# A change to a kernel

A Trainium2 kernel in raw Bass. Each change is traced through the code before it is run; then its result is given, and at the end why.

## The inputs

From the reference program:

~~~python
kernel_name = 'mk_lm_tower_d2_tok_ids512_r4_09aa1a'
~~~

The reference program's inputs, by name, type and shape:

~~~text
x: int32 [4, 512]
L0_tok_glove_tab: float32 [25000, 75]
L0_tok_fast_tab: float32 [25000, 75]
L0_tok_levy_tab: float32 [25000, 75]
L0_tok_W_glove: float32 [128, 75]
L0_tok_b_glove: float32 [128]
L0_tok_W_fast: float32 [128, 75]
L0_tok_b_fast: float32 [128]
L0_tok_W_levy: float32 [128, 75]
L0_tok_b_levy: float32 [128]
L0_tok_gW1_glove: float32 [10, 75]
L0_tok_gb1_glove: float32 [10]
L0_tok_gW2_glove: float32 [1, 10]
L0_tok_gb2_glove: float32 [1]
L0_tok_gW1_fast: float32 [10, 75]
L0_tok_gb1_fast: float32 [10]
L0_tok_gW2_fast: float32 [1, 10]
L0_tok_gb2_fast: float32 [1]
L0_tok_gW1_levy: float32 [10, 75]
L0_tok_gb1_levy: float32 [10]
L0_tok_gW2_levy: float32 [1, 10]
L0_tok_gb2_levy: float32 [1]
L0_attn_qkv_w: float32 [128, 384]
L0_attn_qkv_b: float32 [384]
L0_attn_ln_g: float32 [128]
L0_attn_ln_b: float32 [128]
L0_attn_out_w: float32 [128, 128]
L0_attn_out_b: float32 [128]
L0_ffn_gfc1_w: float32 [128, 128]
L0_ffn_gfc1_b: float32 [128]
L0_ffn_gfc2_w: float32 [8, 128]
L0_ffn_gfc2_b: float32 [8]
L0_ffn_W1: float32 [512, 128]
L0_ffn_b1: float32 [512]
L0_ffn_W2: float32 [128, 512]
L0_ffn_b2: float32 [128]
L0_ffn_ln_g: float32 [128]
L0_ffn_ln_b: float32 [128]
L0_ffn_tv_W1: float32 [8, 512, 128]
L0_ffn_tv_b1: float32 [8, 512]
L0_ffn_tv_W2: float32 [8, 128, 512]
L0_ffn_tv_b2: float32 [8, 128]
L0_ffn_tv_ln_g: float32 [8, 128]
L0_ffn_tv_ln_b: float32 [8, 128]
L1_attn_gamma: float32 [128]
L1_attn_w_qkv: float32 [128, 1536]
L1_attn_b_qkv: float32 [1536]
L1_attn_w_a: float32 [128, 512]
L1_attn_b_a: float32 [512]
L1_attn_w_out: float32 [512, 128]
L1_attn_b_out: float32 [128]
L1_ffn_gate_w: float32 [128, 8]
L1_ffn_w1: float32 [8, 128, 512]
L1_ffn_b1: float32 [8, 512]
L1_ffn_w2: float32 [8, 512, 128]
L1_ffn_b2: float32 [8, 128]
L1_ffn_ln_g: float32 [128]
L1_ffn_ln_b: float32 [128]
~~~

## The kernel

This version passes the check below. Parts that the changes do not touch are left out, as marked.

~~~python
from contextlib import ExitStack
import concourse.bass as bass
from concourse import mybir
ALU = mybir.AluOpType
ACT = mybir.ActivationFunctionType
F32 = mybir.dt.float32
I32 = mybir.dt.int32
X = mybir.AxisListType.X
HALF_PI = 1.5707963267948966
LN_EXP, TANH_SIN, GELU = "natural_log_exp_and_others", "silu_and_others", "gelu_and_others"
P = 128
B, S, D = 4, 512, 128
T = S // P
# ... lines 14 to 18 left out
FC = FF // P
# ... lines 20 to 25 left out
ROWS = E * CAP + P
XW = D + 1
# ... lines 28 to 42 left out
STEPS = {
# ... lines 44 to 66 left out
    "D.act": ["xT"],
# ... lines 68 to 83 left out
    "F.pool": ["hb"],
# ... lines 85 to 88 left out
    "F.act": ["xT"],
# ... lines 90 to 95 left out
    "G.act": ["o"],
    "S.pe": ["tr"],
    "S.pe2": ["kv"],
    "S.act": ["kt"],
    "S.act2": ["s"],
# ... lines 101 to 112 stand in the diff
    "Z2.dve": ["gt", "nt", "rem", "in", "ej", "er", "ew", "em", "ei", "de", "en", "eb", "eo", "ed", "oi"],
    "R.pe": ["cnt"],
    "Q.pe": ["tr"],
    "Q.act": ["x"],
    "K.dve2": ["y"],
# ... lines 118 to 122 left out
    "Y.dve": ["a0", "a1", "h0", "a2", "a3", "h1"],
}
ORDER = {
    "sp": (
        "V0.0 V1.0 V2.0 V3.0 V4.0 V5.0 V6.0 V7.0 X0.0 X1.0 X2.0 X3.0 X4.0 X5.0 X6.0 X7.0 X8.0 X9.0 X10.0 M0.0 M1.0 "
# ... lines 128 to 136 stand in the diff
        "E2.0 E2.1 E2.3 T3.3 T3.5 T3.7 A3.2 C3.0 C3.2 O3.2 O3.4 D3.3 H3.0 H3.2 H3.4 E3.0 E3.1 E3.3 F0.3 F0.5 F0.7 "
        "F0.15 F0.23 F0.31 F0.13 F0.21 F0.29 F0.37 G0.0 G0.2 G0.4 G0.5 G0.8 G1.0 G1.2 G1.4 G1.5 G1.8 G2.0 G2.2 G2.4 "
        "G2.5 G2.8 G3.0 G3.4 G3.8 I0.3 I0.5 R0.1 F1.3 F1.5 F1.7 F1.15 F1.23 F1.31 F1.13 F1.21 F1.29 F1.37 G4.0 G4.2 "
        "G4.4 G4.5 G4.8 G5.0 G5.2 G5.4 G5.5 G5.8 G6.0 G6.2 G6.4 G6.5 G6.8 G7.0 G7.4 G7.8 I1.3 I1.5 R1.1 F2.3 F2.5 "
        "F2.7 F2.15 F2.23 F2.31 F2.13 F2.21 F2.29 F2.37 G8.0 G8.2 G8.4 G8.5 G8.8 G9.0 G9.2 G9.4 G9.5 G9.8 G10.0 "
        "G10.2 G10.4 G10.5 G10.8 G11.0 G11.4 G11.8 I2.3 I2.5 R2.1 Q0.0 K0.1 K0.3 K1.1 K1.3 K2.1 K2.3 Q1.0 K3.1 K3.3 "
        "K4.1 K4.3 K5.1 K5.3 K6.1 K6.3 Q2.0 K7.1 K7.3 K8.1 K8.3 K9.1 K9.3 K10.1 K10.3 Q3.0 K11.1 K11.3 K12.1 K12.3 "
        "K13.1 K13.3 Q4.0 K14.1 K14.3 K15.1 K15.3 K16.1 K16.3 F3.3 F3.5 F3.7 F3.15 F3.23 F3.31 F3.13 F3.21 F3.29 "
        "F3.37 G12.0 G12.2 G12.4 G12.5 G12.8 G13.0 G13.2 G13.4 G13.5 G13.8 G14.0 G14.2 G14.4 G14.5 G14.8 G15.0 G15.4 "
        "G15.8 I3.3 I3.5 R3.1 Q5.0 K17.1 K17.3 K18.1 K18.3 Q6.0 K19.1 K19.3 K20.1 K20.3 K21.1 K21.3 K22.1 K22.3 Q7.0 "
        "K23.1 K23.3 K24.1 K24.3 K25.1 K25.3 K26.1 K26.3 Q8.0 K27.1 K27.3 K28.1 K28.3 K29.1 K29.3 K30.1 K30.3 Q9.0 "
        "K31.1 K31.3 K32.1 K32.3 K33.1 K33.3 K34.1 K34.3 Q10.0 K35.1 K35.3 K36.1 K36.3 K37.1 K37.3 K38.1 K38.3"),
    "act": (
        "T0.1 T0.4 T0.6 T0.8 A0.5 B0.0 B0.2 B0.4 B0.6 C0.1 O0.1 O0.3 D0.1 D0.4 H0.1 E0.1 E0.2 E0.5 T1.1 T1.4 T1.6 "
# ... lines 151 to 164 stand in the diff
        "B2.5 B2.7 C2.1 C2.3 O2.0 O2.5 D2.0 D2.2 H2.3 H2.5 E2.4 E2.6 T3.0 T3.2 A3.0 A3.4 B3.1 B3.3 B3.5 B3.7 C3.1 "
        "C3.3 O3.0 O3.5 D3.0 D3.2 H3.3 H3.5 E3.4 E3.6 F0.0 F0.2 F0.6 F0.9 F0.17 F0.25 F0.33 F0.11 F0.19 F0.27 F0.35 "
        "F0.14 F0.22 F0.30 F0.38 G0.1 G0.9 G1.1 G1.9 G2.1 G2.9 G3.1 G3.9 I0.0 I0.2 I0.3 I0.6 I0.8 R0.0 R0.2 F1.0 "
        "F1.2 F1.6 F1.9 F1.17 F1.25 F1.33 F1.11 F1.19 F1.27 F1.35 F1.14 F1.22 F1.30 F1.38 G4.1 G4.9 G5.1 G5.9 G6.1 "
        "G6.9 G7.1 G7.9 I1.0 I1.2 I1.3 I1.6 I1.8 R1.0 R1.2 F2.0 F2.2 F2.6 F2.9 F2.17 F2.25 F2.33 F2.11 F2.19 F2.27 "
        "F2.35 F2.14 F2.22 F2.30 F2.38 G8.1 G8.9 G9.1 G9.9 G10.1 G10.9 G11.1 G11.9 I2.0 I2.2 I2.3 I2.6 I2.8 R2.0 "
        "R2.2 Z0.0 Z1.0 K0.0 K0.4 K1.0 K1.4 K2.0 K2.4 K3.0 K3.4 K4.0 K4.4 K5.0 K5.4 K6.0 K6.4 K7.0 K7.4 K8.0 K8.4 "
        "K9.0 K9.4 K10.0 K10.4 K11.0 K11.4 K12.0 K12.4 K13.0 K13.4 K14.0 K14.4 K15.0 K15.4 K16.0 K16.4 F3.0 F3.2 "
        "F3.6 F3.9 F3.17 F3.25 F3.33 F3.11 F3.19 F3.27 F3.35 F3.14 F3.22 F3.30 F3.38 G12.1 G12.9 G13.1 G13.9 G14.1 "
        "G14.9 G15.1 G15.9 I3.0 I3.2 I3.3 I3.6 I3.8 R3.0 R3.2 Z2.0 K17.0 K17.4 K18.0 K18.4 K19.0 K19.4 K20.0 K20.4 "
        "K21.0 K21.4 K22.0 K22.4 K23.0 K23.4 K24.0 K24.4 K25.0 K25.4 K26.0 K26.4 K27.0 K27.4 K28.0 K28.4 K29.0 K29.4 "
        "K30.0 K30.4 K31.0 K31.4 K32.0 K32.4 K33.0 K33.4 K34.0 K34.4 K35.0 K35.4 K36.0 K36.4 K37.0 K37.4 K38.0 K38.4 "
        "Y0.1 Y1.1 Y2.1 Y3.1"),
}
def lm_tower(nc, a, out):
    xs = nc.dram_tensor("dealt", (ROWS, XW), F32, kind="Internal").ap()
    yo = nc.dram_tensor("experts_out", (2 * B * S, D), F32, kind="Internal").ap()
    ctx = ExitStack()
    with ctx:
        def sb(name, shape, dt=F32):
            return ctx.enter_context(nc.sbuf_tensor(name, shape, dt))
# ... lines 186 to 190 left out
        def wait(eng, step, b):
            if b >= 0:
                eng.wait_ge(sem[step.rsplit(".", 1)[0]], count(step, b))
# ... lines 194 to 196 left out
        def did(ins, step, b):
            name = step.rsplit(".", 1)[0]
            emitted[name] = emitted.get(name, 0) + 1
            assert emitted[name] == count(step, b), (step, b, emitted[name])
            ins.then_inc(sem[name], 1)
# ... lines 202 to 226 left out
        ES = TABLES * DIM + TABLES
# ... lines 228 to 233 left out
        eT1 = [take([P, S]) for i in range(2)]
        eT2 = [take([ES - P, S]) for i in range(2)]
# ... lines 236 to 249 left out
        goal = [few("goal%d" % i, [P, 2, T], I32) for i in range(B)]
# ... lines 251 to 259 left out
        before = few("before", [P, B * T + 1, E])
# ... lines 261 to 282 left out
        stat_a = few("stat_a", [P, T, 6])
        mv_a = few("mv_a", [P, T, 2])
# ... lines 285 to 291 left out
        mv_i = few("mv_i", [P, T, 2])
        ve_i = few("ve_i", [P, 2, T])
        rstd_i = few("rstd_i", [P, 2, T])
# ... lines 295 to 307 left out
        xy = [sb("xy%d" % i, [P, 2, T, XW]) for i in range(2)]
# ... lines 309 to 338 left out
        den = few("den", [P, T * HEADS0])
        rden = few("rden", [P, T * HEADS0])
# ... lines 341 to 369 left out
        s1_i = few("s1_i", [P, 2, T])
# ... lines 371 to 398 left out
        eb1 = few("eb1", [P, E, FC])
        eb2 = sb("eb2", [E, D])
        b2e = sb("b2e", [P, E * D])
        rix = few("rix", [P, T, E], mybir.dt.uint32)
        r1 = few("r1", [P, 4, T])
# ... lines 404 to 410 stand in the diff
                "H.b": "H.dve.b2", "E.down": "E.dve.res", "F.tr": "F.act.xT", "G.tr": "S.act.kt",
                "G.qk0": "G.dve.m0", "G.qk1": "G.dve.m1", "G.av": "G.act.o", "G.out": "G.dve2.h",
                "I.tr": "I.act.xT", "I.lg": "I.dve.sub", "R.cnt": "R.dve.rk", "Q.tr": "Q.act.x",
                "K.up": "K.dve2.y"}
        READ.update({"E.up%d" % c: "E.act.ht%d" % c for c in range(FC)})
        READ.update({"F.a%d" % p: "F.acte.e%d" % p for p in range(PAIRS)})
        READ.update({"F.v%d" % t: "F.dvev.v%d" % t for t in range(T)})
        READ.update({"F.q%d" % p: "F.dveq.q%d" % p for p in range(PAIRS)})
        READ.update({"F.k%d" % p: "F.dveq.k%d" % p for p in range(PAIRS)})
        READ.update({"A.qkv%d" % t: "A.dve.qkv%d" % t for t in range(T)})
        GROUPS = {("T", 3): ["tr1", "tr2"], ("T", 5): ["xT"], ("T", 7): ["h"],
                  ("A", 2): ["qkv%d" % t for t in range(T)],
# ... lines 423 to 442 left out
        def room(pe, g, b):
            at, last = place[g, b]
            if last:
                wait(pe, READ[last[0]], state(last[1]) if last[0] == "G.tr" else last[1])
# ... lines 447 to 450 left out
        def of(g, b):
            return place[g, b][0]
# ... lines 453 to 476 left out
        s_deal = [ctx.enter_context(nc.semaphore("s_deal%d" % b)) for b in range(B)]
# ... lines 478 to 489 left out
        def _(sp):
            sp.dma_start(idx[:], a["idx"]).then_inc(s_idx, 16)
            for dst, src in ((gw1, a["gw1"]), (gw2, a["gw2"]), (gb2, row("gb2", TABLES)),
                             (wtok1, a["wtok"][0:P, :]), (wtok2, a["wtok"][P:ES, :]), (lnr, a["lnr"])):
                sp.dma_start(dst[:], src).then_inc(s_wtok, 16)
            for dst, src in ((wqkv0, a["wqkv0"]), (bqkv0, row("bqkv0", 3 * D)), (wo0, a["wo0"]),
                             (bo0, row("bo0", D)), (lngb0, a["lngb0"])):
                sp.dma_start(dst[:], src).then_inc(s_w0, 16)
            for dst, src in ((g1t, a["g1t"]), (g2r, a["g2r"]), (gcol, a["gcol"]), (w1t, a["w1t"]), (w2t, a["w2t"]),
                             (b1t, a["b1t"]), (b2w, row("b2", D)), (sel, a["sel"])):
                sp.dma_start(dst[:], src).then_inc(s_w1, 16)
            sp.wait_ge(s_gather[1], 16 * T)
            sp.wait_ge(s_const, 4)
            for dst, src in ((tvb2[0:P:J, :], a["tvb2"]), (tvb1[0:P:J, :], a["tvb1"]), (tv1, a["tv1"]), (tv2, a["tv2"])):
                sp.dma_start(dst[:], src).then_inc(s_w1, 16)
            for dst, src in ((wq, a["wq"]), (wo1, a["wo1"]), (bq1, a["bq1"]), (bv1, row("bv1", HEADS1 * HD1)),
                             (bo1, row("bo1", D)), (gam, a["gam"]), (causal, a["causal"])):
                sp.dma_start(dst[:], src).then_inc(s_w2, 16)
            for dst, src in ((gate, a["gate"]), (lngb1, a["lngb1"]), (eb1, a["eb1"]), (eb2, a["eb2"]), (rank, a["rank"]), (ids, a["ids"]),
                             (b2e, a["eb2"].rearrange("e d -> (e d)").rearrange("(o n) -> o n", o=1).to_broadcast([P, E * D]))):
                sp.dma_start(dst[:], src).then_inc(s_w3, 16)
# ... lines 511 to 516 left out
            def section_X(q, ph):
                f, j, m = BATCHES[q]
                for b in range(PHASES[f - 1][0] + 1 if f else 0, PHASES[f][0] + 1):
                    sp.wait_ge(s_deal[b], 16 * 2 * T)
# ... lines 521 to 523 left out
                else:
                    wait(sp, "T.peh.h", B - 1)
                for t in range(j, j + m):
                    at = sp.value_load(off[f][0:1, t:t + 1], min_val=0, max_val=E * CAP)
                    sp.dma_start(tiles(f, t, 1)[:, 0, :], xs[bass.ds(at, P), :]).then_inc(s_xg[q], 16)
# ... lines 529 to 559 left out
        def _(pool):
            def gather(b):
                for t in range(T):
                    pool.indirect_dma_start(
                        e_in[b][:, t, :], None, a["tables"],
                        bass.IndirectOffsetOnAxis(ap=idx[:, b * T + t:b * T + t + 1], axis=0)).then_inc(s_gather[b], 16)
# ... lines 566 to 599 left out
                gather(b)
                if b == B - 1:
                    pool.memset(ones, 1.0).then_inc(s_qz, 1)
            def section_A(b, ph):
                i = b % 2
                if ph == 3:
                    if b == 0:
                        pool.wait_ge(s_banks, 2)
                    wait(pool, "A.dve.st3", b)
                    hb = h[:, b * T:(b + 1) * T, :]
                    did(pool.tensor_tensor(hb, hb, bo0[:].unsqueeze(1).to_broadcast([P, T, D]), ALU.add), "A.pool.hb", b)
            def section_B(b, ph):
                i = b % 2
                if ph == 5:
                    wait(pool, "B.act.kabs", b)
                    wait(pool, "B.act.sq", b)
                    did(pool.tensor_tensor(amp[:, :, D:], kab[:], sq[:, :, D:], ALU.mult), "B.pool.k3", b)
            def section_D(b, ph):
                i = b % 2
                hb = h[:, b * T:(b + 1) * T, :]
                if ph == 3:
                    pool.wait_ge(s_lnb, 1)
                    wait(pool, "D.dve.x3", b)
                    did(pool.tensor_tensor(hb, hb, lnw[:, 1, :].unsqueeze(1).to_broadcast([P, T, D]), ALU.add),
                        "D.pool.hb", b)
            def section_H(b, ph):
                i = b % 2
                hb = h[:, b * T:(b + 1) * T, :]
# ... lines 628 to 631 left out
            def section_F(b, ph):
                i = b % 2
                hb = h[:, b * T:(b + 1) * T, :]
                if ph == 3:
                    if b == 0:
                        pool.wait_ge(s_w2, 16 * 7)
                    wait(pool, "F.dve.x3", b)
                    did(pool.tensor_tensor(hb, hb, bo1[:].unsqueeze(1).to_broadcast([P, T, D]), ALU.add), "F.pool.hb", b)
            def section_I(b, ph):
                i = b % 2
                if ph == 1:
# ... lines 643 to 658 stand in the diff
                at = tiles(f, j, 1)[:, 0, :]
                pool.indirect_dma_start(
                    yo, bass.IndirectOffsetOnAxis(ap=at[:, D:XW].bitcast(I32), axis=0), at[:, 0:D], None,
                    bounds_check=2 * B * S - 1, oob_is_err=False).then_inc(s_yo[BATCH_OF[n]], 16)
            each("pool", {"L": section_L, "A": section_A, "B": section_B, "D": section_D, "H": section_H,
                         "F": section_F, "I": section_I, "R": section_R, "W": section_W})
        @block.tensor
        def _(pe):
# ... lines 667 to 681 left out
            def section_T(b, ph):
                i = b % 2
                if ph == 3:
                    p1 = room(pe, "T.tr1", b)
# ... lines 686 to 688 left out
                    did(last, "T.pe.tr1", b)
                    p2 = room(pe, "T.tr2", b)
# ... lines 691 to 693 left out
                if ph == 5:
                    p3 = room(pe, "T.xT", b)
                    wait(pe, "T.act.eT1", b)
                    pe.matmul(p3[:], wtok1[:], eT1[i][:], start=True, stop=False)
                    wait(pe, "T.act.eT2", b)
                    did(pe.matmul(p3[:], wtok2[:], eT2[i][:], start=False, stop=True), "T.pe.xT", b)
                if ph == 7:
                    p3 = room(pe, "T.h", b)
                    wait(pe, "T.act.xT", b)
# ... lines 703 to 705 left out
            def section_A(b, ph):
                i = b % 2
                if ph == 2:
                    if b == 0:
                        pe.wait_ge(s_made, 1)
                    for t in range(T):
                        p = room(pe, "A.qkv%d" % t, b)
                        wait(pe, "T.act.xT", b)
# ... lines 714 to 760 left out
            def section_D(b, ph):
                i = b % 2
                if ph == 3:
                    p = room(pe, "D.tr", b)
                    wait(pe, "D.dve.x3", b)
# ... lines 766 to 768 left out
            def section_H(b, ph):
                i = b % 2
                if ph == 0:
# ... lines 772 to 774 left out
                    wait(pe, "D.act.xT", b)
# ... lines 776 to 808 left out
            def section_F(b, ph):
                i = b % 2
                if ph == 3:
                    p = room(pe, "F.tr", b)
                    wait(pe, "F.dve.x3", b)
# ... lines 814 to 816 left out
                if ph == 5:
                    if b == 0:
                        pe.wait_ge(s_w2, 16 * 7)
                    for t in range(T):
                        p = room(pe, "F.v%d" % t, b)
                        wait(pe, "F.act.xT", b)
                        did(pe.matmul(p[:], xT_f[:, t * P:(t + 1) * P], wq[:, 2 * 512:3 * 512], start=True, stop=True),
                            "F.pev.v%d" % t, b)
                if ph >= 7:
                    j = (ph - 7) // 8
                    if (ph - 7) % 8 == 0:
# ... lines 828 to 830 left out
                        wait(pe, "F.act.xT", b)
                        did(pe.matmul(p[:], wq[:, 3 * 512 + j * P:3 * 512 + (j + 1) * P], xT_f[:], start=True, stop=True),
                            "F.pea.a%d" % j, b)
                    if (ph - 7) % 8 == 6:
                        for at, name in enumerate("qk"):
                            p = room(pe, "F.%s%d" % (name, j), b)
                            wait(pe, "F.act.xT", b)
# ... lines 838 to 890 left out
            def section_I(b, ph):
# ... lines 892 to 897 left out
                if ph == 5:
                    p = room(pe, "I.lg", b)
                    wait(pe, "I.act.xT", b)
# ... lines 901 to 942 left out
        def _(act):
# ... lines 944 to 948 left out
            def inverse_root(name, b, variance, bias, logs, roots):
                tables(LN_EXP)
                wait(act, "%s.dve.%s" % (name, "var" if name == "F" else "mv3"), b)
                did(act.activation(logs, variance, ACT.Ln, bias=bias), "%s.actr.ln" % name, b)
                wait(act, "%s.actr.ln" % name, b)
                did(act.activation(roots, logs, ACT.Exp, scale=-0.5), "%s.actr.rstd" % name, b)
            tables(LN_EXP)
            act.wait_ge(s_w0, 16 * 5)
            act.activation(wide[:], wo0[:], ACT.Copy, scale=lngb0[:, 0:1]).then_inc(s_raw, 1)
# ... lines 958 to 961 left out
            def section_T(b, ph):
                i = b % 2
                if ph == 1:
                    tables(LN_EXP)
                    wait(act, "T.dve.sub", b)
                    did(act.activation(lg[i][:, 3], lg[i][:, 2], ACT.Exp), "T.act.exp", b)
                if ph == 4:
                    wait(act, "T.pe.tr1", b)
                    wait(act, "T.pe.xT", b - 2)
                    did(act.activation(eT1[i][:], of("T.tr1", b)[:], ACT.Copy), "T.act.eT1", b)
                    wait(act, "T.pe.tr2", b)
                    did(act.activation(eT2[i][:], of("T.tr2", b)[0:ES - P, :], ACT.Copy), "T.act.eT2", b)
                if ph == 6:
                    wait(act, "T.pe.xT", b)
                    wait(act, "A.pe.qkv3", b - 1)
                    wait(act, "T.peh.h", b - 1)
                    did(act.activation(xT_a[:], of("T.xT", b)[:], ACT.Copy), "T.act.xT", b)
                if ph == 8:
                    wait(act, "T.peh.h", b)
                    did(act.activation(h[:, b * T:(b + 1) * T, :].rearrange("p t c -> p (t c)"), of("T.h", b)[:], ACT.Copy),
                        "T.acth.h", b)
            def section_A(b, ph):
                if ph == 5:
                    act.wait_ge(s_eps, 1)
                    inverse_root("A", b, mv_a[:, :, 1], eps[:], ve_a[:], rstd_a[:])
            def section_B(b, ph):
                qk = qkv[:, :, 0:2 * D]
                if ph == 0:
                    wait(act, "A.dve.qkv3", b)
                    wait(act, "B.dve.fc", b - 1)
                    did(act.activation(sq[:], qk, ACT.Square), "B.act.sq", b)
                if ph == 2:
# ... lines 994 to 997 left out
                    did(act.activation(n2[:, 2], n2[:, 1], ACT.Exp, scale=-0.5), "B.act.rn", b)
                    did(act.activation(n2[:, 3], n2[:, 1], ACT.Exp, scale=0.5), "B.act.qn", b)
                    wait(act, "B.act.qn", b)
                    wait(act, "B.dve.t1", b - 1)
                    did(act.activation(tq[:], n2[:, 3].rearrange("p (t g) -> p t g", g=16)[:, :, 0:HEADS0], ACT.Exp,
                                       scale=2.0), "B.act.tq", b)
                if ph == 4:
# ... lines 1005 to 1011 left out
                    did(act.activation(lnu[:], lnu[:], ACT.Ln, bias=tiny[:]), "B.act.lnu", b)
# ... lines 1013 to 1060 left out
            def section_F(b, ph):
                if ph == 1:
                    inverse_root("F", b, ve_f[:], 0.0, low[:], rstd_f[:])
                if ph == 4:
                    if b == 0:
                        act.wait_ge(s_w2, 16 * 7)
                        act.activation(gam2[:], gam[:], ACT.Copy, scale=float(D) ** 0.5).then_inc(s_gam, 1)
                        act.activation(nba[:], bq1[:, 2, :], ACT.Copy, scale=-1.0).then_inc(s_gam, 1)
# ... lines 1069 to 1073 left out
                if ph >= 7:
                    j, step = (ph - 7) // 8, (ph - 7) % 8
                    if step == 1:
# ... lines 1077 to 1081 left out
                        did(act.activation(la[:, j, :], of("F.a%d" % j, b)[:], ACT.Exp, scale=-1.0, bias=nba[:, j:j + 1]),
                            "F.acte.e%d" % j, b)
                    if step == 3:
                        tables(LN_EXP)
                        wait(act, "F.dvee.e%d" % j, b)
                        did(act.activation(la[:, j, :], la[:, j, :], ACT.Ln, bias=one[:]), "F.actl.l%d" % j, b)
                    if step == 5:
                        tables(LN_EXP)
                        wait(act, "F.dves.cut%d" % j, b)
                        did(act.activation(lb[:, j, :], lb[:, j, :], ACT.Exp, scale=-1.0), "F.actc.cum%d" % j, b)
                        did(act.activation(la[:, j, :], la[:, j, :], ACT.Exp), "F.actc.inv%d" % j, b)
            def section_G(n, ph):
                k, c = n % 2, n % T
                if ph == 3 and c < T - 1:
                    if n == 0:
                        wait(act, "T.peh.h", B - 1)
                    wait(act, "S.pe.tr", state(n))
                    wait(act, "S.pe2.kv", state(n) - 2)
                    did(act.activation(kt[state(n) % 2][:].rearrange("p a b -> p (a b)"), of("G.tr", n)[:], ACT.Copy),
                        "S.act.kt", state(n))
                if ph == 6:
                    wait(act, "G.pe2.av", n)
                    wait(act, "G.pe3.out", n - 2)
                    did(act.activation(oc[k][:].rearrange("p a b -> p (a b)"), of("G.av", n)[:], ACT.Copy), "G.act.o", n)
                if ph == 7 and c < T - 1:
                    wait(act, "S.pe2.kv", state(n))
                    wait(act, "G.pe2.av", n - 1)
                    did(act.activation(ss[k][:].rearrange("p a b -> p (a b)"), bank[7][:], ACT.Copy, scale=HD1 ** -0.5),
                        "S.act2.s", state(n))
            def section_I(b, ph):
                if ph == 4:
                    if b == 0:
                        act.wait_ge(s_w3, 16 * 7)
                    wait(act, "I.pe.tr", b)
# ... lines 1116 to 1121 stand in the diff
                    did(act.activation(rt[:, 1], rt[:, 0], ACT.Exp), "I.act.exp", b)
            def section_Q(q, ph):
                g, j0, m = BATCHES[q]
                if ph == 1:
                    wait(act, "Q.pe.tr", q)
                    did(act.activation(tiles(g, j0, m)[:, :, 0:D],
                                       of("Q.tr", q)[:, 0:m * P].rearrange("p (j d) -> p j d", j=m),
                                       ACT.Identity, bias=lngb1[:, 1:2], scale=lngb1[:, 0:1]), "Q.act.x", q)
            def section_K(n, ph):
                g, j = OF_TILE[n]
                if ph == 2:
# ... lines 1133 to 1139 left out
                    for c in range(FC):
                        last = act.activation(hid[n % DEEP][:, c * P:(c + 1) * P], of("K.up", n)[:, c * P:(c + 1) * P], ACT.Gelu,
                                              bias=eb1[:].rearrange("p e c -> p (e c)")[:, bass.ds(e * FC + c, 1)])
                    did(last, "K.act.ht", n)
            def section_Y(b, ph):
                wait(act, "R.dve.w", b)
                for t in range(T):
                    if t % 2 == 0:
                        act.wait_ge(s_yg[b + (t // 2 if b == B - 1 else 0)], 16)
                    did(act.activation(yg[b][:, t, 1, :], yg[b][:, t, 1, :], ACT.Copy, scale=wts[:, b * T + t, 1:2]),
                        "Y.act.s%d" % t, b)
            each("act", {"T": section_T, "A": section_A, "B": section_B, "C": section_C, "O": section_O,
# ... lines 1152 to 1154 left out
        def _(dve):
            dve.wait_ge(s_wtok, 16 * 6)
            dve.tensor_copy(gw2b[:], gw2[:].unsqueeze(2).to_broadcast([GATE_H, TABLES, P])).then_inc(s_gw2b, 1)
            dve.wait_ge(s_gv, 1)
            dve.tensor_copy(gatev[:], bank[7][:, 0:TABLES * (DIM + 1)].rearrange("p (t c) -> p t c", t=TABLES))\
               .then_inc(s_gatev, 1)
# ... lines 1161 to 1169 stand in the diff
                if name in "EFI":
                    wait(dve, "%s.dve.mv3" % name, b)
            def normalise(name, b, src, means, scale, dst):
                wait(dve, "%s.actr.rstd" % name, b)
                for t in range(T):
                    did(dve.tensor_scalar(dst[:, t, :], src[:, t, :], means[:, t, 0:1], scale[:, t:t + 1],
                                          ALU.subtract, ALU.mult), "%s.dve.x%d" % (name, t), b)
# ... lines 1177 to 1181 left out
            def section_T(b, ph):
# ... lines 1183 to 1187 left out
                if ph == 0:
                    dve.wait_ge(s_gather[b], 16 * T)
                    did(dve.tensor_tensor(epr, ein, gatev[:, :, 0:DIM].unsqueeze(1).to_broadcast([P, T, TABLES, DIM]),
                                          ALU.mult), "T.dve.prod", b)
# ... lines 1192 to 1194 left out
                    did(dve.tensor_tensor(lg[i][:, 1], lg[i][:, 0], gb2[:].unsqueeze(1).to_broadcast([P, T, TABLES]),
                                          ALU.add), "T.dve.bias", b)
                    wait(dve, "T.dve.bias", b)
                    did(dve.tensor_reduce(lg[i][:, 4, :, 0], lg[i][:, 1], X, ALU.max), "T.dve.max", b)
                    wait(dve, "T.dve.max", b)
                    did(dve.tensor_tensor(lg[i][:, 2], lg[i][:, 1], lg[i][:, 4, :, 0:1].to_broadcast([P, T, TABLES]),
                                          ALU.subtract), "T.dve.sub", b)
# ... lines 1202 to 1204 left out
                if ph == 2:
                    wait(dve, "T.act.exp", b)
                    did(dve.tensor_reduce(lg[i][:, 4, :, 1], lg[i][:, 3], X, ALU.add), "T.dve.den", b)
                    wait(dve, "T.dve.den", b)
                    did(dve.reciprocal(lg[i][:, 4, :, 2], lg[i][:, 4, :, 1]), "T.dve.rden", b)
                    wait(dve, "T.dve.rden", b)
                    wait(dve, "T.pe.tr2", b - 2)
                    did(dve.tensor_tensor(alpha, lg[i][:, 3], lg[i][:, 4, :, 2:3].to_broadcast([P, T, TABLES]),
                                          ALU.mult), "T.dve.alpha", b)
                    wait(dve, "T.dve.alpha", b)
                    did(dve.tensor_tensor(esc, ein, alpha.unsqueeze(3).to_broadcast([P, T, TABLES, DIM]),
                                          ALU.mult), "T.dve.scaled", b)
# ... lines 1217 to 1224 stand in the diff
                        wait(dve, "A.pe.qkv%d" % t, b)
                        wait(dve, "C.pe.kv", b - 1)
                        did(dve.scalar_tensor_tensor(qkv[:, t, 0:3 * D], of("A.qkv%d" % t, b)[:, 0:3 * D], rstd_a[:, t:t + 1],
                                                     bqkv0[:], ALU.mult, ALU.add), "A.dve.qkv%d" % t, b)
            def section_B(b, ph):
# ... lines 1230 to 1234 left out
                if ph == 3:
# ... lines 1236 to 1238 left out
                    did(dve.tensor_tensor(u[:].rearrange("p t (g c) -> p t g c", c=HD0), qk,
                                          rn.unsqueeze(3).to_broadcast([P, T, 16, HD0]), ALU.mult), "B.dve.u", b)
                if ph == 5:
# ... lines 1242 to 1246 left out
                    did(dve.tensor_scalar(pw[:], pw[:], -2.0, 1.5, ALU.mult, ALU.add), "B.dve.pw", b)
# ... lines 1248 to 1250 left out
                    did(dve.tensor_tensor(l, l, pw[:].unsqueeze(2).to_broadcast([P, T * HEADS0, HD0]), ALU.mult), "B.dve.pl", b)
                if ph == 7:
                    wait(dve, "B.act.sin", b)
                    wait(dve, "B.pool.k3", b)
                    did(dve.tensor_tensor(fs[:], amp[:], fs[:], ALU.mult), "B.dve.fs", b)
                    wait(dve, "B.act.cos", b)
                    did(dve.tensor_tensor(fc[:], amp[:], fc[:], ALU.mult), "B.dve.fc", b)
# ... lines 1258 to 1284 left out
            def section_O(b, ph):
# ... lines 1286 to 1289 left out
                if ph == 5:
                    wait(dve, "O.pe.out", b)
                    wait(dve, "O.actr.rstd", b)
                    wait(dve, "A.pool.hb", b)
                    for t in range(T):
                        ht_ = h[:, b * T + t, :]
                        did(dve.scalar_tensor_tensor(ht_, of("O.out", b)[:, t * P:(t + 1) * P], rstd_o[:, t:t + 1], ht_,
                                                     ALU.mult, ALU.add), "O.dve.h%d" % t, b)
            def section_D(b, ph):
                i = b % 2
                hb = h[:, b * T:(b + 1) * T, :]
# ... lines 1301 to 1306 left out
            def section_H(b, ph):
                i = b % 2
                hb = h[:, b * T:(b + 1) * T, :]
# ... lines 1310 to 1327 left out
            def section_E(b, ph):
                hb = h[:, b * T:(b + 1) * T, :]
# ... lines 1330 to 1339 left out
                if ph == 6:
                    wait(dve, "E.actr.rstd", b)
                    wait(dve, "D.pool.hb", b)
                    for t in range(T):
                        wait(dve, "E.dve.g%d" % t, b)
                        ht_ = h[:, b * T + t, :]
                        did(dve.scalar_tensor_tensor(ht_, res[:, t, :], rstd_e[:, t:t + 1], ht_, ALU.mult, ALU.add),
                            "E.dve.h%d" % t, b)
            def section_F(b, ph):
                i = b % 2
                hb = h[:, b * T:(b + 1) * T, :]
# ... lines 1351 to 1367 left out
                if ph >= 7:
# ... lines 1369 to 1379 left out
                    if step == 7:
                        wait(dve, "F.actc.cum%d" % j, b)
                        wait(dve, "F.peq.q%d" % j, b)
                        did(dve.scalar_tensor_tensor(qq[:, j, :], of("F.q%d" % j, b)[:], bq1[:, 0, j:j + 1], lb[:, j, :],
                                                     ALU.add, ALU.mult), "F.dveq.q%d" % j, b)
                        wait(dve, "F.actc.inv%d" % j, b)
                        wait(dve, "F.peq.k%d" % j, b)
                        did(dve.scalar_tensor_tensor(kk[:, j, :], of("F.k%d" % j, b)[:], bq1[:, 1, j:j + 1], la[:, j, :],
                                                     ALU.add, ALU.mult), "F.dveq.k%d" % j, b)
            def section_G(n, ph):
                if ph == 1:
                    if n == 0:
                        wait(dve, "T.peh.h", B - 1)
                    wait(dve, "G.pe2.av", n - 2)
                    for m in range(2):
                        wait(dve, "G.pe.qk%d" % m, n)
                        did(dve.tensor_tensor(sim[n % 2][:, m], of("G.qk%d" % m, n)[:].rearrange("p (a b) -> p a b", a=PAIRS),
                                              causal[:].unsqueeze(1).to_broadcast([P, PAIRS, P]), ALU.mult), "G.dve.m%d" % m, n)
                if ph == 9:
                    wait(dve, "G.pe3.out", n)
                    wait(dve, "F.pool.hb", n // T)
                    did(dve.tensor_tensor(h[:, n, :], h[:, n, :], of("G.out", n)[:, 0:D], ALU.add), "G.dve2.h", n)
            def section_I(b, ph):
                i = b % 2
                hb = h[:, b * T:(b + 1) * T, :]
                if ph == 0:
                    wait(dve, "G.dve2.h", b * T + 3)
                    statistics("I", b, hb, stat_i, mv_i)
                    did(dve.tensor_scalar(ve_i[:, 0], mv_i[:, :, 1], EPS, None, ALU.add), "I.dve.ve", b)
                    did(dve.tensor_scalar(ve_i[:, 1], mv_i[:, :, 1], 1.0 + EPS, EPS * EPS, ALU.mult, ALU.add), "I.dve.vv", b)
                    if b == 0:
                        dve.wait_ge(s_w3, 16 * 7)
                    if b >= 2:
                        dve.wait_ge(s_deal[b - 2], 16 * 2 * T)
                    did(dve.tensor_copy(xy[i][:, :, :, D:].bitcast(I32), ids[:, b].unsqueeze(3)), "I.dvei.id", b)
                if ph == 2:
                    wait(dve, "I.pool.rstd", b)
                    for t in range(T):
# ... lines 1418 to 1429 stand in the diff
                    did(dve.tensor_reduce(r1[:, 0], lgt, X, ALU.max), "I.dve.max", b)
                    wait(dve, "I.dve.max", b)
                    did(dve.tensor_tensor(rt[:, 0], lgt, r1[:, 0].unsqueeze(2).to_broadcast([P, T, E]), ALU.subtract),
                        "I.dve.sub", b)
                if ph == 8:
                    wait(dve, "I.act.exp", b)
                    did(dve.tensor_reduce(r1[:, 1], rt[:, 1], X, ALU.add), "I.dve.den", b)
                    wait(dve, "I.dve.den", b)
                    did(dve.reciprocal(r1[:, 2], r1[:, 1]), "I.dve.rden", b)
                    wait(dve, "I.dve.rden", b)
                    did(dve.tensor_tensor(rt[:, 2], rt[:, 1], r1[:, 2].unsqueeze(2).to_broadcast([P, T, E]), ALU.mult),
                        "I.dve.p", b)
                    wait(dve, "I.dve.p", b)
                    for t in range(T):
                        did(dve.max(rt[:, 3, t, :], rt[:, 2, t, :]), "I.dve.top%d" % t, b)
# ... lines 1445 to 1506 left out
            def section_Z(z, ph):
# ... lines 1508 to 1546 left out
                if z == 2:
# ... lines 1548 to 1554 left out
                    did(dve.tensor_tensor(left[:, 0, E:], ntile[:, 0], ntile[:, 2], ALU.subtract), "Z2.dve.rem", 0)
# ... lines 1556 to 1559 left out
                    did(dve.scalar_tensor_tensor(ejr[:, 1, 0:n], ej[:, 0:n, E - 1], -float(E), ejr[:, 0, 0:n], ALU.mult, ALU.add),
# ... lines 1561 to 1565 left out
                    did(dve.tensor_tensor(gap[:, 1], gap[:, 0], left[:, 0], ALU.subtract), "Z2.dve.de", 0)
# ... lines 1567 to 1569 left out
            def section_K(n, ph):
                g, j = OF_TILE[n]
                if ph == 0:
# ... lines 1573 to 1582 left out
                    did(dve.tensor_copy(w1s[n % WAYS][:], big[:, bass.ds(e * FF, FF)]), "K.dve.w1", n)
                if ph == 4:
                    wait(dve, "K.pe2.down", n)
                    e = expert.pop(n)
                    did(dve.tensor_tensor(tiles(g, j, 1)[:, 0, 0:D], of("K.up", n)[:, 0:D], b2e[:, bass.ds(e * D, D)], ALU.add),
# ... lines 1588 to 1594 stand in the diff
                        dve.wait_ge(s_yg[b + (t // 2 if b == B - 1 else 0)], 16)
                    did(dve.scalar_tensor_tensor(hb[:, t, :], yg[b][:, t, 0, :], wts[:, b * T + t, 0:1], hb[:, t, :],
                                                 ALU.mult, ALU.add), "Y.dve.a%d" % t, b)
                    if t % 2:
                        wait(dve, "Y.act.s%d" % t, b)
                        wait(dve, "Y.dve.a%d" % t, b)
                        did(dve.tensor_tensor(hb[:, t - 1:t + 1], hb[:, t - 1:t + 1], yg[b][:, t - 1:t + 1, 1], ALU.add),
                            "Y.dve.h%d" % (t // 2), b)
            each("dve", {"T": section_T, "A": section_A, "B": section_B, "C": section_C, "O": section_O,
# ... lines 1604 to 1606 left out
def lay(i):
# ... lines 1608 to 1613 left out
    a["tables"] = np.concatenate([np.asarray(i["L0_tok_%s_tab" % n]) for n in names], axis=1)
    a["gw1"] = np.stack([np.concatenate([i["L0_tok_gW1_" + n], np.asarray(i["L0_tok_gb1_" + n])[:, None]], axis=1)
                         for n in names], axis=1)
    a["gw2"] = np.stack([np.asarray(i["L0_tok_gW2_" + n])[0] for n in names], axis=1)
# ... lines 1618 to 1624 left out
    a["lngb0"] = np.stack([i["L0_attn_ln_g"], i["L0_attn_ln_b"]], axis=1)
# ... lines 1626 to 1677 left out
~~~

## The check

Each version is built for the chip and then run in the instruction-level simulator with its race detector on. The run must end, and the outputs must be finite and agree with the reference within bounds. A version can fail by a data race, a semaphore race, a deadlock, NaN or inf, wrong values, a read of memory that it has not written, or a refusal by the build. The simulator fills memory that was never written with NaN and refuses most reads of bytes that still belong to an earlier tile.

## Change 1, to the kernel above

~~~diff
--- before.py
+++ after.py
@@ -101,12 +101,13 @@
     "G.dve": ["m0", "m1"],
     "G.dve2": ["h"],
     "I.dve": ["st%d" % t for t in range(T)] + ["mv%d" % t for t in range(T)] + ["ve", "vv"] + ["y%d" % t for t in range(T)]
-    + ["s1", "s2"] + ["x%d" % t for t in range(T)] + ["max", "sub", "den", "rden", "p"] + ["top%d" % t for t in range(T)]
+    + ["s1", "s2"] + ["max", "sub", "den", "rden", "p"] + ["top%d" % t for t in range(T)]
     + ["at%d" % t for t in range(T)] + ["is0", "is1"],
     "I.dvei": ["id"],
     "I.pool": ["rstd"],
     "I.pe": ["tr", "lg"],
     "I.act": ["xT", "exp"],
+    "I.actx": ["x%d" % t for t in range(T)],
     "R.dve": ["m", "w"] + ["c%d" % t for t in range(T)] + ["rk", "at", "pk", "pr", "pi"],
     "Z0.dve": ["gt", "nt", "in", "ej", "er", "em", "ei", "de", "en", "eb", "eo", "ed", "oi", "ca", "cd"],
     "Z1.dve": ["gt", "nt", "rem", "ba", "bb", "d1"],
@@ -128,9 +129,10 @@
         "M2.0 M3.0 M3.1 U0.0 U1.0 U2.0 U3.0 U3.1"),
     "pool": (
         "L2.0 L3.0 A0.3 B0.5 D0.3 H0.6 A1.3 B1.5 D1.3 H1.6 A2.3 B2.5 D2.3 H2.6 A3.3 B3.5 D3.3 H3.6 F0.3 I0.1 R0.3 "
-        "F1.3 I1.1 R1.3 F2.3 I2.1 R2.3 W0.0 W1.0 W2.0 W3.0 W4.0 W5.0 W6.0 W7.0 W8.0 W9.0 W10.0 W11.0 W12.0 W13.0 "
-        "W14.0 W15.0 W16.0 F3.3 I3.1 R3.3 W17.0 W18.0 W19.0 W20.0 W21.0 W22.0 W23.0 W24.0 W25.0 W26.0 W27.0 W28.0 "
-        "W29.0 W30.0 W31.0 W32.0 W33.0 W34.0 W35.0 W36.0 W37.0 W38.0"),
+        "R0.4 R0.5 R0.6 F1.3 I1.1 R1.3 R1.4 R1.5 R1.6 F2.3 I2.1 R2.3 R2.4 R2.5 R2.6 W0.0 W1.0 W2.0 W3.0 W4.0 W5.0 "
+        "W6.0 W7.0 W8.0 W9.0 W10.0 W11.0 W12.0 W13.0 W14.0 W15.0 W16.0 F3.3 I3.1 R3.3 R3.4 R3.5 R3.6 W17.0 W18.0 "
+        "W19.0 W20.0 W21.0 W22.0 W23.0 W24.0 W25.0 W26.0 W27.0 W28.0 W29.0 W30.0 W31.0 W32.0 W33.0 W34.0 W35.0 W36.0 "
+        "W37.0 W38.0"),
     "pe": (
         "T0.3 T0.5 T0.7 A0.2 C0.0 C0.2 O0.2 O0.4 D0.3 H0.0 H0.2 H0.4 E0.0 E0.1 E0.3 T1.3 T1.5 T1.7 A1.2 C1.0 C1.2 "
         "O1.2 O1.4 D1.3 H1.0 H1.2 H1.4 E1.0 E1.1 E1.3 T2.3 T2.5 T2.7 A2.2 C2.0 C2.2 O2.2 O2.4 D2.3 H2.0 H2.2 H2.4 "
@@ -151,14 +153,14 @@
         "T1.8 A1.5 B1.0 B1.2 B1.4 B1.6 C1.1 O1.1 O1.3 D1.1 D1.4 H1.1 E1.1 E1.2 E1.5 T2.1 T2.4 T2.6 T2.8 A2.5 B2.0 "
         "B2.2 B2.4 B2.6 C2.1 O2.1 O2.3 D2.1 D2.4 H2.1 E2.1 E2.2 E2.5 T3.1 T3.4 T3.6 T3.8 A3.5 B3.0 B3.2 B3.4 B3.6 "
         "C3.1 O3.1 O3.3 D3.1 D3.4 H3.1 E3.1 E3.2 E3.5 F0.1 F0.4 F0.8 F0.16 F0.24 F0.32 F0.10 F0.18 F0.26 F0.34 F0.12 "
-        "F0.20 F0.28 F0.36 G0.3 G0.6 G0.7 G1.3 G1.6 G1.7 G2.3 G2.6 G2.7 G3.6 I0.4 I0.7 F1.1 F1.4 F1.8 F1.16 F1.24 "
-        "F1.32 F1.10 F1.18 F1.26 F1.34 F1.12 F1.20 F1.28 F1.36 G4.3 G4.6 G4.7 G5.3 G5.6 G5.7 G6.3 G6.6 G6.7 G7.6 "
-        "I1.4 I1.7 F2.1 F2.4 F2.8 F2.16 F2.24 F2.32 F2.10 F2.18 F2.26 F2.34 F2.12 F2.20 F2.28 F2.36 G8.3 G8.6 G8.7 "
-        "G9.3 G9.6 G9.7 G10.3 G10.6 G10.7 G11.6 I2.4 I2.7 Q0.1 K0.2 K1.2 K2.2 Q1.1 K3.2 K4.2 K5.2 K6.2 Q2.1 K7.2 "
-        "K8.2 K9.2 K10.2 Q3.1 K11.2 K12.2 K13.2 Q4.1 K14.2 K15.2 K16.2 F3.1 F3.4 F3.8 F3.16 F3.24 F3.32 F3.10 F3.18 "
-        "F3.26 F3.34 F3.12 F3.20 F3.28 F3.36 G12.3 G12.6 G12.7 G13.3 G13.6 G13.7 G14.3 G14.6 G14.7 G15.6 I3.4 I3.7 "
-        "Q5.1 K17.2 K18.2 Q6.1 K19.2 K20.2 K21.2 K22.2 Q7.1 K23.2 K24.2 K25.2 K26.2 Q8.1 K27.2 K28.2 K29.2 K30.2 "
-        "Q9.1 K31.2 K32.2 K33.2 K34.2 Q10.1 K35.2 K36.2 K37.2 K38.2 Y0.0 Y1.0 Y2.0 Y3.0"),
+        "F0.20 F0.28 F0.36 G0.3 G0.6 G0.7 G1.3 G1.6 G1.7 G2.3 G2.6 G2.7 G3.6 I0.4 I0.9 I0.7 F1.1 F1.4 F1.8 F1.16 "
+        "F1.24 F1.32 F1.10 F1.18 F1.26 F1.34 F1.12 F1.20 F1.28 F1.36 G4.3 G4.6 G4.7 G5.3 G5.6 G5.7 G6.3 G6.6 G6.7 "
+        "G7.6 I1.4 I1.9 I1.7 F2.1 F2.4 F2.8 F2.16 F2.24 F2.32 F2.10 F2.18 F2.26 F2.34 F2.12 F2.20 F2.28 F2.36 G8.3 "
+        "G8.6 G8.7 G9.3 G9.6 G9.7 G10.3 G10.6 G10.7 G11.6 I2.4 I2.9 I2.7 Q0.1 K0.2 K1.2 K2.2 Q1.1 K3.2 K4.2 K5.2 "
+        "K6.2 Q2.1 K7.2 K8.2 K9.2 K10.2 Q3.1 K11.2 K12.2 K13.2 Q4.1 K14.2 K15.2 K16.2 F3.1 F3.4 F3.8 F3.16 F3.24 "
+        "F3.32 F3.10 F3.18 F3.26 F3.34 F3.12 F3.20 F3.28 F3.36 G12.3 G12.6 G12.7 G13.3 G13.6 G13.7 G14.3 G14.6 G14.7 "
+        "G15.6 I3.4 I3.9 I3.7 Q5.1 K17.2 K18.2 Q6.1 K19.2 K20.2 K21.2 K22.2 Q7.1 K23.2 K24.2 K25.2 K26.2 Q8.1 K27.2 "
+        "K28.2 K29.2 K30.2 Q9.1 K31.2 K32.2 K33.2 K34.2 Q10.1 K35.2 K36.2 K37.2 K38.2 Y0.0 Y1.0 Y2.0 Y3.0"),
     "dve": (
         "T0.0 T0.2 A0.0 A0.4 B0.1 B0.3 B0.5 B0.7 C0.1 C0.3 O0.0 O0.5 D0.0 D0.2 H0.3 H0.5 E0.4 E0.6 T1.0 T1.2 A1.0 "
         "A1.4 B1.1 B1.3 B1.5 B1.7 C1.1 C1.3 O1.0 O1.5 D1.0 D1.2 H1.3 H1.5 E1.4 E1.6 T2.0 T2.2 A2.0 A2.4 B2.1 B2.3 "
@@ -404,7 +406,7 @@
         one = few("one", [P, 1])
         eps = few("eps", [P, 1])
         bank = [ctx.enter_context(nc.psum_tensor("bank%d" % i, [P, S], F32)) for i in range(8)]
-        READ = {"T.tr1": "T.act.eT1", "T.tr2": "T.act.eT2", "T.h": "T.acth.h", "T.xT": "T.act.xT",
+        READ = {"T.tr1": "T.act.eT1", "T.tr2": "T.act.eT2", "T.h": "A.dve.mv3", "T.xT": "T.act.xT",
                 "C.trc": "C.act.qc", "C.trs": "C.act.qs", "C.kv": "C.dve.km1", "C.o0": "C.dve.o0",
                 "C.o1": "C.dve.o1", "O.tr": "O.act.oT", "O.out": "O.dve.h3",
                 "D.tr": "D.act.xT", "H.gh": "H.act.gh", "H.g": "H.dve.g", "H.w1": "H.dve.w1", "H.w2": "H.dve.w2",
@@ -643,16 +645,16 @@
                     wait(pool, "I.dve.vv", b)
                     did(pool.tensor_tensor(rstd_i[:], ve_i[:], mhalf[:], ALU.pow), "I.pool.rstd", b)
             def section_R(b, ph):
-                if ph == 3:
-                    if b == 0:
+                if ph >= 3:
+                    t = ph - 3
+                    if b == 0 and t == 0:
                         pool.wait_ge(s_zero, 16 * len(FILL))
                     wait(pool, "R.dve.pi", b)
                     wait(pool, "I.dvei.id", b)
-                    for t in range(T):
-                        for k in range(2):
-                            pool.indirect_dma_start(
-                                xs, bass.IndirectOffsetOnAxis(ap=goal[b][:, k, t:t + 1], axis=0),
-                                xy[b % 2][:, k, t, :], None).then_inc(s_deal[b], 16)
+                    for k in range(2):
+                        pool.indirect_dma_start(
+                            xs, bass.IndirectOffsetOnAxis(ap=goal[b][:, k, t:t + 1], axis=0),
+                            xy[b % 2][:, k, t, :], None).then_inc(s_deal[b], 16)
             def section_W(n, ph):
                 f, j = OF_TILE[n]
                 wait(pool, "K.dve2.y", n)
@@ -1116,6 +1118,12 @@
                     wait(act, "I.pe.lg", b - 1)
                     did(act.activation(xT_i[:], of("I.tr", b)[:], ACT.Identity, bias=lngb1[:, 1:2], scale=lngb1[:, 0:1]),
                         "I.act.xT", b)
+                if ph == 9:
+                    wait(act, "I.dve.s2", b)
+                    for t in range(T):
+                        ht_ = h[:, b * T + t, :]
+                        did(act.activation(ht_, ht_, ACT.Identity, bias=s1_i[:, 1, t:t + 1], scale=s1_i[:, 0, t:t + 1]),
+                            "I.actx.x%d" % t, b)
                 if ph == 7:
                     tables(LN_EXP)
                     wait(act, "I.dve.sub", b)
@@ -1161,9 +1169,11 @@
             dve.wait_ge(s_gatev, 1)
             dve.tensor_tensor(gb2[:], gb2[:], gatev[:, :, DIM], ALU.add).then_inc(s_banks, 1)
             dve.wait_ge(s_banks, 1)
-            def statistics(name, b, src, stats, means):
+            def statistics(name, b, src, stats, means, other=None):
                 for t in range(T):
                     did(dve.bn_stats(stats[:, t, :], src[:, t, :]), "%s.dve.st%d" % (name, t), b)
+                if other:
+                    wait(dve, other, b)
                 for t in range(T):
                     wait(dve, "%s.dve.st%d" % (name, t), b)
                     did(dve.bn_aggr(means[:, t, :], stats[:, t, :]), "%s.dve.mv%d" % (name, t), b)
@@ -1217,8 +1227,8 @@
             def section_A(b, ph):
                 i = b % 2
                 if ph == 0:
-                    wait(dve, "T.acth.h", b)
-                    statistics("A", b, h[:, b * T:(b + 1) * T, :], stat_a, mv_a)
+                    wait(dve, "T.peh.h", b)
+                    statistics("A", b, of("T.h", b)[:].rearrange("p (t c) -> p t c", t=T), stat_a, mv_a, "T.acth.h")
                 if ph == 4:
                     wait(dve, "A.actr.rstd", b)
                     for t in range(T):
@@ -1418,12 +1428,9 @@
                         did(dve.tensor_scalar(xy[i][:, :, t, 0:D], hb[:, t, :].unsqueeze(1).to_broadcast([P, 2, D]), mv_i[:, t, 0:1], rstd_i[:, 1, t:t + 1],
                                               ALU.subtract, ALU.mult), "I.dve.y%d" % t, b)
                 if ph == 3:
-                    did(dve.tensor_tensor(s1_i[:, 1], mv_i[:, :, 0], rstd_i[:, 0], ALU.mult), "I.dve.s1", b)
+                    wait(dve, "I.actx.x3", b - 1)
+                    did(dve.scalar_tensor_tensor(s1_i[:, 1], mv_i[:, :, 0], -1.0, rstd_i[:, 0], ALU.mult, ALU.mult), "I.dve.s1", b)
                     did(dve.tensor_scalar(s1_i[:, 0], rstd_i[:, 0], 1.0, None, ALU.add), "I.dve.s2", b)
-                    wait(dve, "I.dve.s2", b)
-                    for t in range(T):
-                        did(dve.tensor_scalar(hb[:, t, :], hb[:, t, :], s1_i[:, 0, t:t + 1], s1_i[:, 1, t:t + 1],
-                                              ALU.mult, ALU.subtract), "I.dve.x%d" % t, b)
                 if ph == 6:
                     wait(dve, "I.pe.lg", b)
                     lgt = of("I.lg", b)[:, 0:T * E].rearrange("p (t e) -> p t e", t=T)
@@ -1588,7 +1595,7 @@
                         "K.dve2.y", n)
             def section_Y(b, ph):
                 wait(dve, "R.dve.w", b)
-                wait(dve, "I.dve.x3", b)
+                wait(dve, "I.actx.x3", b)
                 hb = h[:, b * T:(b + 1) * T, :]
                 for t in range(T):
                     if t % 2 == 0:
~~~

### Trace

1. Hunks, in order:
   - `STEPS`: `x0..x3` leave `I.dve`; a new name `I.actx` holds them.
   - Pool order: `Rb.3` becomes `Rb.3 Rb.4 Rb.5 Rb.6`.
   - ACT order: `Ib.9` goes between `Ib.4` and `Ib.7`.
   - `READ["T.h"]`: `T.acth.h` becomes `A.dve.mv3`, the release of the PSUM bank of `T.h`.
   - `section_R` on pool: the loop over t becomes phases 3 to 6; touches `goal`, `xy`, `s_deal`.
   - ACT `section_I` phase 9: in-place scale and bias on `h`, with `s1_i`.
   - `statistics`: a new argument `other`, waited on between the `st` and `mv` loops.
   - DVE `section_A` phase 0: the statistics read the `T.h` bank instead of `h`; the wait becomes `T.peh.h`.
   - DVE `section_I` phase 3: a new sign for `s1`, a wait on `I.actx.x3` of b-1, the `x` loop removed.
   - DVE `section_Y`: waits `I.actx.x3`.

2. `STEPS` counts. `did` asserts `emitted[name] == count(step, b)`. On `I.dve` the sequence is now st, mv, ve, vv, y, s1, s2, max and so on, and the code issues it in that order: phase 0, 2, 3, 6, 8 for each b, as the DVE order string has `I0.0 I0.2 I0.3 I0.6 I0.8`. On `I.actx` phase 9 emits x0 to x3 once for each b. The counts agree. The two printed waits on `I.dve.x3` are accounted for: one in `section_Y` is moved, and no other printed line names it.

3. Pool split. For b = 0, phase 3 has t = 0, and the `s_zero` wait comes first; phases 4, 5, 6 have t = 1, 2, 3. Each issues k = 0, 1, so 8 DMAs add 16 each: 128 on `s_deal[0]`, equal to `16 * 2 * T` with T = 4. For b = 3 the order string has `R3.3 R3.4 R3.5 R3.6` too. The four phases are adjacent, so the queue carries the same sequence. Closed.

4. ACT phase 9. Does it write `h` before the DVE has read it for `y`? The `y` steps and `s2` increment the one semaphore `I.dve`, and `wait(act, "I.dve.s2", b)` needs the cumulative count, which includes y0 to y3, st0 to st3 and s1. So all those reads and both rows of `s1_i` are complete. Values: old was h*(1+r) - mu*r; new is h*s1[0] + s1[1] with s1[1] = (mu * -1.0) * r. They are equal. Bias and scale as [P, 1] operands are legal for ACTIVATE, as the Trainium skill says in its ScalarE page. That page also names identity-like fillers as present in every set, and the neighbouring `I.act.xT` uses Identity.

5. Reuse of `s1_i`. For b = 1 the DVE overwrites `s1_i` while ACT may still be reading batch 0. `wait(dve, "I.actx.x3", b - 1)` precedes `s1`, and `s2` follows on the same queue. Closed. Is there a cycle? ACT I0.4 waits the PE transpose, which needs the `y` results of I0.2; I0.9 waits I0.3; I0.7 waits I0.6. DVE I1.3 waits ACT I0.9, which sits far earlier. No cycle appears. `section_Y` reads and writes `h` after `I.actx.x3`, which closes the final use.

6. Release of the `T.h` bank. Two readers exist now: ACT `T.acth.h` and DVE `bn_stats`. `room` for the next user waits `A.dve.mv3`. On the DVE the `mv` loop comes after `if other: wait(dve, other, b)` with `T.acth.h`, and each `mv` waits its `st`. So mv3 implies that both readers have finished. The next PE write is safe. A deadlock is not created: ACT T0.8 and DVE A0.0 both need only PE T0.7.

7. The two readers against each other. ACT phase 8 waits `T.peh.h` and reads the whole bank; DVE A phase 0 waits `T.peh.h` and reads four 128-column pieces of the same bank. Nothing orders them. The Trainium skill's PSUM page states that two engines on one bank and quadrant collide, reads against reads included. Whether the simulator reports a pair of reads is not shown by any printed line, so this stays a possible fault.

8. Writing of `h`. The removed line `wait(dve, "T.acth.h", b)` used to stand before the `st` steps. Who relied on an `st` increment to mean that `h` is written? Pool, section A phase 3:
   `wait(pool, "A.dve.st3", b)` then `pool.tensor_tensor(hb, hb, bo0..., ALU.add)` with `hb = h[:, b * T:(b + 1) * T, :]`.
   Before, st3 was issued after the DVE had waited for `T.acth.h`, so the chain was ACT write, DVE wait, st3, pool. Now st3 is issued after `T.peh.h` only; the wait on `T.acth.h` comes after the four `st` instructions, so their increments carry no knowledge of ACT's write of `h`.

9. Test for another chain, b = 0. Pool order is `L2.0 L3.0 A0.3`; the block for phase 3 is printed whole: `s_banks` at 2, then st3, then the add. The printed increment of `s_banks` is on the `gb2` add in the DVE preamble; the other is in a left-out line, and serves b = 0 alone. For b = 1 only st3 is waited on. Pool order before A1.3 is `B0.5 D0.3 H0.6`, all of batch 0. PE T1.7 waits `T.act.xT`, and ACT's `T1.8` comes later, so neither `T.peh.h` nor the DVE's T1 steps can depend on the batch 1 write of `h`.

10. So for b = 1: ACT `T.acth.h` writes `h[:, 4:8, :]` after `T.peh.h`; pool reads and writes the same bytes after st3. Neither waits for the other. If ACT is late, the add reads old bytes and ACT then overwrites the added bias. The time of four `bn_stats` may let ACT finish first, so values may well come out right, but the accesses are unordered and a race detector does not need the bad order to happen. Batches 2 and 3 repeat it.

11. Later users of `h`: `O.dve.h` waits `A.pool.hb`, and the DVE has by then passed its wait on `T.acth.h`, so those are ordered. Only the pool add lost its edge.

12. Weighing. The pool split, the new ACT normalisation and the bank release all close. The unordered pair on `h` between ACT's copy and the pool's in-place add exists on every schedule. The double read of the `T.h` bank is a second, less certain fault of the same class. Wrong values or a read of unwritten `h` would need ACT to be late. The forecast is a data race on `h`.

Verdict before the run: it fails with a data race (chance of passing: 5 in 100).

### Result

The version failed with a data race.

~~~text
PsumBankConflict: PSUM bank conflict (core 0): Activation READ(bank3) and the earlier DVE READ(bank3) both use PSUM bank 3, partitions 0-31, and nothing orders them: the earlier instruction is DVE instruction #19 and engine Activation is only synchronized with DVE instructions through #15.
Prior Instruction I-7148 : DVE BNStats out=[dt.float32@arena2_set+1203:[[3056, 128], [1, 6]]] in=[dt.float32@bank3_set+384:[[512, 128], [1, 128]]]  update:S[A_dve]++1
Current Instruction I-4789 : ACT Activation wait:S[T_peh]>=1 out=[dt.float32@h_set:[[2048, 128], [1, 512]]] in=[dt.float32@bank3_set:[[512, 128], [1, 512]], 0, 1, 0] func=ActivationFunctionType.Copy  update:S[T_acth]++1
~~~

## Trying a fix

Step 7 found this: Activation I-4789, `T.acth.h`, reads bank3 unordered with DVE BNStats I-7148, instruction #19; Activation knows DVE only through #15. A repair must order the two reads, statistics first to keep their early start, and give the pool add its `T.acth.h` edge (steps 8 to 10).

~~~diff
--- before.py
+++ after.py
@@ -608,5 +608,5 @@
                     if b == 0:
                         pool.wait_ge(s_banks, 2)
-                    wait(pool, "A.dve.st3", b)
+                    wait(pool, "T.acth.h", b)
                     hb = h[:, b * T:(b + 1) * T, :]
                     did(pool.tensor_tensor(hb, hb, bo0[:].unsqueeze(1).to_broadcast([P, T, D]), ALU.add), "A.pool.hb", b)
@@ -981,4 +981,5 @@
                 if ph == 8:
                     wait(act, "T.peh.h", b)
+                    wait(act, "A.dve.st3", b)
                     did(act.activation(h[:, b * T:(b + 1) * T, :].rearrange("p t c -> p (t c)"), of("T.h", b)[:], ACT.Copy),
                         "T.acth.h", b)
~~~

ACT now reads the bank after st3, and pool adds after ACT's copy. The `mv` steps still wait for that copy, so mv3 releases the bank after both readers. No cycle appears: the `st` steps need only `T.peh.h`, and A precedes nothing that T.8 needs from the DVE. No step count changes. A third fault in the normalisation or an omitted line remains the main risk. Chance of passing: 88 in 100.

The patched version passed the check.

The pass confirms that reading the bank first on the DVE and then on ACT removes the conflict; on a chip the patched version was not run. It cures the fault and gives up overlap of the copy with the statistics. The pool edge was not tested alone. In the forecast, "A precedes nothing that T.8 needs from the DVE" is false: T.8 needs `A.dve.st3`, which A phase 0 issues, yet no cycle follows.

## Why change 1 failed

The rule stands in the Trainium skill's PSUM page: two engines on one bank and quadrant collide when they access it at the same time, reads against reads included. One PE increment that releases both readers does not order them. In the kernel before the change the DVE read `h` after `T.acth.h`, so the statistics did not touch the bank. A run on a chip would be spoiled if the reads overlap: the page measured wrong data and status 1004.

The trace in hindsight. The class was right, but the trace ranked another pair first: the reported conflict is its step 7, called "less certain" in step 12. The message settles that the checker reports reads against reads.
Step 6 is right that no deadlock is created, but false in "both need only PE T0.7": to finish, DVE A0.0 also waits for ACT T0.8, through `wait(dve, other, b)`. Step 2 is false in "The two printed waits on `I.dve.x3`": only one is printed, in `section_Y`.
Steps 8 to 10, the pool add on `h` ordered only by `A.dve.st3`, hold on the printed code; the failing run stopped earlier and did not show that pair. The patched version orders it with `wait(pool, "T.acth.h", b)`, so its pass does not show what the checker would have said of it. Step 9 set aside one `s_banks` increment in left-out lines.

To carry over. When a second engine is made to read or write a PSUM bank, check that an edge orders it with each other engine that uses the same bank and quadrant, since two engines there at the same time collide even if both only read, and check who relied on the wait that was moved.
